# A change to a kernel

A Trainium2 kernel in raw Bass. Each change is traced through the code before it is run; then its result is given, and at the end why.

## The inputs

From the reference program:

~~~python
kernel_name = 'mk_perceiver_d1_seqx_r2_18a80c'
~~~

The reference program's inputs, by name, type and shape:

~~~text
x: float32 [4, 128, 512]
ctx_768: float32 [4, 2048, 384]
L0_xattn_Wq: float32 [512, 512]
L0_xattn_bq: float32 [512]
L0_xattn_Wk: float32 [384, 512]
L0_xattn_bk: float32 [512]
L0_xattn_Wv: float32 [384, 512]
L0_xattn_bv: float32 [512]
L0_attn_W_dq: float32 [512, 128]
L0_attn_W_uq: float32 [128, 512]
L0_attn_q_ln_g: float32 [128]
L0_attn_q_ln_b: float32 [128]
L0_attn_W_dkv: float32 [512, 128]
L0_attn_W_ukv: float32 [128, 1024]
L0_attn_kv_ln_g: float32 [128]
L0_attn_kv_ln_b: float32 [128]
L0_attn_W_o: float32 [512, 512]
L0_ffn_gate_w: float32 [16, 512]
L0_ffn_bias_e: float32 [16]
L0_ffn_up_w: float32 [16, 256, 512]
L0_ffn_down_w: float32 [16, 512, 256]
L0_ffn_shared_up: float32 [1024, 512]
L0_ffn_shared_down: float32 [512, 1024]
~~~

## The kernel

This version passes the check below. Parts that the changes do not touch are left out, as marked.

~~~python
from contextlib import ExitStack
import numpy as np
import concourse.bass as bass
from concourse import mybir
P = 128
F32 = mybir.dt.float32
F32R = mybir.dt.float32r
U8 = mybir.dt.uint8
ALU = mybir.AluOpType
ACT = mybir.ActivationFunctionType
AX = mybir.AxisListType
SHARED_BLOCKS = 4
def layer_program(nc, x, ctx_in, wq, wkT, wv, wd, wu, woT, experts, bq, bk, bv, gate, bias_e,
                  gammas_betas, out):
    NB, S, D = x.shape
    NKEY, TD = ctx_in.shape[1:]
    DC = D // P
    TC = TD // P
    CHUNK = 512
    KT = CHUNK // P
    NCH = NKEY // CHUNK
    G = NB * NCH
    HEADS = 16
    DH = D // HEADS
    ROWS = P // DH
    HT = HEADS // ROWS
    NX = experts.shape[0]
    NE = gate.shape[2]
    NSH = NX - NE
    IC = 2
    HALF = DC * IC * P
    T = NB * S
    GROUPS, PER, TOP_GROUPS, TOP_K, ROUTED_SCALE = 4, 4, 2, 4, 2.5
    EPS = 1e-5
    XSCALE = float(D) ** -0.5
    HSCALE = float(DH) ** -0.5
    RING = 7
    NW = 5
    W_Q, W_K, W_V, W_D, W_O = range(NW)
    assert S == P and HALF == IC * D and NE == GROUPS * PER and wd.shape[2] == 2 * P
    assert NB == 4 and HT == 4 and ROWS == 4 and NCH == KT == 4 and NSH == SHARED_BLOCKS
    with ExitStack() as es:
        def sb(name, shape, dt=F32):
            return es.enter_context(nc.sbuf_tensor(name, shape, dt))
        def at(name, shape, offset, dt=F32):
            return nc.alloc_sbuf_tensor_at(name, shape, dt, offset=offset)
        def f32(ap):
            return ap.bitcast(F32)
        def sem(name):
            return es.enter_context(nc.semaphore(name))
        ident = sb("ident", [P, P])
        upper = sb("upper", [P, P])
        lowest = sb("lowest", [P, 1])
        mhalf = sb("mhalf", [P, 2])
        earlier = sb("earlier", [P, NE, NE])
        bq_s = sb("bq_s", [P, DC])
        bk_s = sb("bk_s", [P, DC])
        bk2 = sb("bk2", [P, DC, 2], F32R)
        bv_s = sb("bv_s", [P, D])
        gate_s = sb("gate_s", [P, DC, NE])
        gate_h = sb("gate_h", [P, DC, NE], F32R)
        gate_l = sb("gate_l", [P, DC, NE], F32R)
        bias_s = sb("bias_s", [P, NE])
        gb_s = sb("gb_s", [P, 2, 2])
        res = sb("res", [P, NB, D])
        xn = sb("xn", [P, 2, D])
        xT_h = sb("xT_h", [P, DC, T], F32R)
        xT_l = sb("xT_l", [P, DC, T], F32R)
        raw = sb("raw", [P, 2, 2 * HALF])
        uw_at = -(-nc.sbuf_base // 32) * 32
        sb("uw_space", [P, 4 * HALF])
        UW = at("UW", [P, 4 * HALF], uw_at, F32R)
        DW = sb("DW", [P, 4 * HALF], F32R)
        wv_w = sb("wv_w", [P, 2, TC * D], F32R)
        qk_s = sb("qk_s", [P, 2, D])
        v_s = sb("v_s", [P, 2, D])
        hw = sb("hw", [P, 2, HEADS // ROWS * P])
        stats = sb("stats", [P, 3 * NB, 6])
        mv = sb("mv", [P, 3 * NB, 2])
        var = sb("var", [P, 3 * NB])
        rstd = sb("rstd", [P, 3 * NB])
        stats2 = sb("stats2", [P, NB, 2, 6])
        mv2 = sb("mv2", [P, NB, 2, 2])
        var2 = sb("var2", [P, NB, 2])
        rstd2 = sb("rstd2", [P, NB, 2])
        ccol = sb("ccol", [P, NB])
        xmax = sb("xmax", [P, G])
        xm = sb("xm", [P, NB])
        xnb = sb("xnb", [P, NB])
        xden = sb("xden", [P, G])
        xsum = sb("xsum", [P, NB])
        xrd = sb("xrd", [P, NB])
        hnb = sb("hnb", [P, NB, HEADS])
        hden = sb("hden", [P, NB, HEADS])
        hrd = sb("hrd", [P, NB, HEADS])
        wq_h, wq_l = UW[:, 0:2 * HALF], UW[:, 2 * HALF:4 * HALF]
        wk_h, wk_l = DW[:, 0:DC * TD], DW[:, DC * TD:2 * DC * TD]
        wu_s = at("wu_s", [P, 3 * D], uw_at)
        cf = at("cf", [P, 2, P], uw_at + 4 * 3 * D)
        hwT_first = at("hwT_first", [P, 2, HT * P], uw_at + 4 * 2 * HALF)
        onorm = at("onorm", [P, TD], uw_at + 4 * 3 * HALF)
        cqn = at("cqn", [P, 2 * P], uw_at + 4 * (3 * HALF + TD))
        oT_h, oT_l = DW[:, 2 * HALF:2 * HALF + TD], DW[:, 2 * HALF + TD:2 * HALF + 2 * TD]
        aT_first = DW[:, 2 * HALF + 2 * TD:3 * HALF + 2 * TD].rearrange("p (i t) -> p i t", i=2)
        masked = sb("masked", [P, HT * P], U8)
        wd_h, wd_l = DW[:, 0:HALF], DW[:, HALF:2 * HALF]
        u_w = [[UW[:, (2 * p + i) * HALF:(2 * p + i + 1) * HALF] for i in range(2)] for p in range(2)]
        d_w = [[DW[:, (2 * p + i) * HALF:(2 * p + i + 1) * HALF] for i in range(2)] for p in range(2)]
        start = -(-nc.sbuf_base // 32) * 32
        RING_B, CT_B, QK_B, S_B, WT_B = RING * KT * TD * 4, 4 * TC * CHUNK * 4, 2 * TC * T * 4, 2 * NKEY * 4, 2 * CHUNK * 4
        sb("arena", [P, (RING_B + CT_B + QK_B + S_B + WT_B) // 4])
        ring_at = start
        ct_at = ring_at + RING_B
        qk_at = ct_at + CT_B
        s_at = qk_at + QK_B
        wt_at = s_at + S_B
        ring = at("ring", [P, RING, KT, TD], ring_at)
        cT = at("cT", [P, 2, 2, TC, CHUNK], ct_at, F32R)
        qk_h = at("qk_h", [P, TC, T], qk_at, F32R)
        qk_l = at("qk_l", [P, TC, T], qk_at + TC * T * 4, F32R)
        sc = at("sc", [P, 2, NKEY], s_at)
        wT = at("wT", [P, 2, CHUNK], wt_at)
        qT_h = at("qT_h", [P, DC, T], s_at, F32R)
        qT_l = at("qT_l", [P, DC, T], s_at + DC * T * 4, F32R)
        wo_w = at("wo_w", [P, 2, DC * D], ct_at, F32R)
        hwT_last = at("hwT_last", [P, 2, HT * P], ring_at)
        aT_last = at("aT_last", [P, 2, HT * P], ring_at + 4096, F32R)
        def hwT(u):
            return (hwT_first if u < NB * ROWS // 2 else hwT_last)[:, u % 2, :]
        def aT(b, i):
            return (aT_first if b < NB // 2 else aT_last)[:, i, :]
        cwb = at("cwb", [P, NE, T], ring_at)
        act = at("act", [P, 2, IC, T], ring_at + 32768)
        gh = at("gh", [P, 2, IC, T], ct_at + 2 * DC * D * 4, F32R)
        gl = at("gl", [P, 2, IC, T], s_at + NB * D * 4, F32R)
        y = at("y", [P, NB, D], s_at)
        r_exp = at("r_exp", [P, NB, NE], qk_at)
        r_one = at("r_one", [P, NB, NE], qk_at + 256)
        r_sco = at("r_sco", [P, NB, NE], qk_at + 512)
        r_sc = at("r_sc", [P, NB, NE], qk_at + 768)
        r_pair = at("r_pair", [P, NB * GROUPS, 6], qk_at + 1024)
        r_gs = at("r_gs", [P, NB, GROUPS], qk_at + 1536)
        r_g1 = at("r_g1", [P, NB, GROUPS, GROUPS], qk_at + 1664)
        r_g2 = at("r_g2", [P, NB, GROUPS, GROUPS], qk_at + 1920)
        r_gr = at("r_gr", [P, NB, GROUPS], qk_at + 2176)
        r_gm = at("r_gm", [P, NB, GROUPS], qk_at + 2304)
        r_msk = at("r_msk", [P, NB, NE], qk_at + 2432)
        r_w = at("r_w", [P, NB, NE], qk_at + 2688)
        r_sum = at("r_sum", [P, NB], qk_at + 2944)
        cw = at("cw", [P, NB, NE], qk_at + 2976)
        cwT = at("cwT", [NE, T], qk_at + 3232)
        r_c1 = at("r_c1", [P, NB, NE, NE], s_at)
        r_c2 = at("r_c2", [P, NB, NE, NE], s_at + 4096)
        cw_dram = nc.dram_tensor("cw_dram", (NE, T), F32, kind="Internal").ap()
        bank = [es.enter_context(nc.psum_tensor(f"bank{i}", [P, 512], F32)) for i in range(8)]
        x_in, small_in = [sem(f"x_in{b}") for b in range(NB)], sem("small_in")
        raw_in = [sem("raw_in0"), sem("raw_in1")]
        ctx_at = [sem(f"ctx_in{i}") for i in range(RING)]
        consts = sem("consts")
        w_hi, w_lo, w_lo_pool = sem("w_hi"), sem("w_lo"), sem("w_lo_pool")
        LO_Q, LO_V, LO_D, LO_O = 1, 2, 3, 4
        u_hi, u_lo, d_hi, d_lo = sem("u_hi"), sem("u_lo"), sem("d_hi"), sem("d_lo")
        var_ok, rstd_ok, xn_ok, xT_mm, xhi_ok, xlo_ok = (sem(n) for n in ("var_ok", "rstd_ok", "xn_ok", "xT_mm", "xhi_ok", "xlo_ok"))
        small_ok, wu_in = sem("small_ok"), sem("wu_in")
        bv_ok = sem("bv_ok")
        q_mm, qhi_ok, qlo_ok, qk_mm, qkhi_ok, qklo_ok, c_mm, c_ok = (sem(n) for n in (
            "q_mm", "qhi_ok", "qlo_ok", "qk_mm", "qkhi_ok", "qklo_ok", "c_mm", "c_ok"))
        cT_mm, cThi_ok, cTlo_ok, s_mm, s_ok, xnb_ok, w_ok, wT_mm, wT_ok, o_mm, o_ok = (sem(n) for n in (
            "cT_mm", "cThi_ok", "cTlo_ok", "s_mm", "s_ok", "xnb_ok", "w_ok", "wT_mm", "wT_ok", "o_mm", "o_ok"))
        oT_mm, oThi_ok, oTlo_ok, att_mm, down_mm, var2_ok, rstd2_ok, cqn_ok, cqT_mm, cf_ok = (sem(n) for n in (
            "oT_mm", "oThi_ok", "oTlo_ok", "att_mm", "down_mm", "var2_ok", "rstd2_ok", "cqn_ok", "cqT_mm", "cf_ok"))
        qkv_mm, qkv_ok, hs_mm, hnb_ok, exp_ok, hrd_ok, hw_ok, hwT_mm, hwT_ok, a_mm, ahi_ok, alo_ok, wo_mm, x2_ok = (sem(n) for n in (
            "qkv_mm", "qkv_ok", "hs_mm", "hnb_ok", "exp_ok", "hrd_ok", "hw_ok", "hwT_mm", "hwT_ok", "a_mm", "ahi_ok", "alo_ok", "wo_mm", "x2_ok"))
        lg_mm, rexp_ok, cw_ok, cwT_mm, cwT_ok, cw_out = (sem(n) for n in ("lg_mm", "rexp_ok", "cw_ok", "cwT_mm", "cwT_ok", "cw_out"))
        CW_PARTS = (0, 2, 4, 8, NE)
        cwb_in = [sem(f"cwb_in{i}") for i in range(len(CW_PARTS) - 1)]
        up_mm, relu_ok, sq_ok, g_ok, acc_mm, y_mm, y_ok, y_out = (sem(n) for n in (
            "up_mm", "relu_ok", "sq_ok", "g_ok", "acc_mm", "y_mm", "y_ok", "y_out"))
        dve_link, pool_link = sem("dve_link"), sem("pool_link")
        IN_SLOT = (3, 2)
        NSMALL = 7
        PAIRS = (NX - 2 - NSH) // 2
        def tok(b):
            return slice(b * S, (b + 1) * S)
        LAG = 5
        POST = NCH - 1 + LAG + 1
        U_STEP = POST + 4
        UNITS = NB * ROWS
        WO_STEP = U_STEP + ROWS - 1 + 3
        STEPS = WO_STEP + NCH * (NB - 1) + 3
        B_S, B_W, B_O, B_POST, B_A = 2, 3, 4, 5, 7
        B_ACC, B_UP = (1, B_O, B_A, B_S), ((B_POST, 0), (6, B_W))
        def rows_bank(b):
            return 1 if b < NB // 2 else B_S
        FIRST = 2
        HT_TOK = T // 2
        UP_SPLIT, DOWN_SPLIT = (25, 26), (28, 30)
        UP_STEP = ((26, 27), (28, 28))
        DOWN_STEP = ((30, 31), (31, 32))
        def half_bank(e, h):
            return B_UP[e][0] if h else B_POST
        def half(h):
            return slice(h * HT_TOK, (h + 1) * HT_TOK)
        def t_bank(g, t):
            return (0, 1, 2 if g == 0 else 6 if g < U_STEP else 0)[t]
        def hs_bank(u):
            return 0 if u % 2 and U_STEP + u > G else 6
        def batch_at(step, first):
            b, r = divmod(step - first, NCH)
            return b if r == 0 and 0 <= b < NB else None
        def unit_at(step, lag):
            u = step - U_STEP - lag
            return u if 0 <= u < UNITS else None
        order = sorted([(POST + 1 + NCH * b, "middle", b) for b in range(NB)] +
                       [(WO_STEP + 1 + NCH * b, "last", b) for b in range(NB)])
# ... lines 216 to 218 left out
        def _(sp):
# ... lines 220 to 222 left out
            def load_chunk(g):
                b, c = divmod(g, NCH)
                if g >= RING:
                    sp.wait_ge(o_mm, g - RING + 1)
                src = ctx_in[b, c * CHUNK:(c + 1) * CHUNK, :].rearrange("(p k) t -> p k t", k=KT)
                sp.dma_start(ring[:, g % RING], src).then_inc(ctx_at[g % RING], 16)
            def load_item(n, src, cols):
                sp.dma_start(raw[:, n % 2, 0:cols], src.rearrange("p c n -> p (c n)")).then_inc(raw_in[n % 2], 16)
            sp.dma_start(bq_s[:], bq).then_inc(small_in, 16)
            sp.dma_start(bk_s[:], bk).then_inc(small_in, 16)
            sp.dma_start(bv_s[:], bv.partition_broadcast(P)).then_inc(small_in, 16)
            sp.dma_start(gate_s[:], gate).then_inc(small_in, 16)
            sp.dma_start(bias_s[:], bias_e.partition_broadcast(P)).then_inc(small_in, 16)
# ... lines 236 to 254 left out
            def load_expert(e, parity):
                sp.dma_start(raw[:, parity, :], experts[bass.ds(e, 1)].rearrange("e p n -> p (e n)")).then_inc(raw_in[parity], 16)
# ... lines 257 to 259 left out
            def load_next(e, parity):
                sp.wait_ge(u_lo, e + 1)
                sp.wait_ge(d_lo, e + 1)
                load_expert(e + 2, parity)
# ... lines 264 to 268 left out
            for i in range(len(CW_PARTS) - 1):
                part = slice(CW_PARTS[i], CW_PARTS[i + 1])
                sp.dma_start(cwb[:, part, :], cw_dram[part, :].partition_broadcast(P)).then_inc(cwb_in[i], 16)
                if i == 1:
# ... lines 273 to 281 left out
        def _(pool):
# ... lines 283 to 295 left out
            def inverse_root(n):
                pool.wait_ge(var_ok, n + 1)
                nc.gpsimd.tensor_tensor(rstd[:, n:n + 1], var[:, n:n + 1], mhalf[:, 0:1], ALU.pow).then_inc(rstd_ok, 1)
            for n in range(NB):
                inverse_root(n)
            pool.wait_ge(w_hi, W_Q + 1)
            nc.gpsimd.tensor_tensor(wq_l[:, 0:HALF], raw[:, 0, 0:HALF], f32(wq_h[:, 0:HALF]), ALU.subtract).then_inc(w_lo_pool, 1)
            pool.wait_ge(w_hi, W_K + 1)
            nc.gpsimd.tensor_tensor(wk_l, raw[:, 1, 0:DC * TD], f32(wk_h), ALU.subtract).then_inc(w_lo_pool, 1)
            pool.wait_ge(xn_ok, NB)
            pool.wait_ge(small_in, 16 * NSMALL)
            nc.gpsimd.tensor_tensor(res[:], res[:], bv_s[:].unsqueeze(1).to_broadcast([P, NB, D]), ALU.add).then_inc(bv_ok, 1)
            for step in range(1, STEPS):
                if (b := batch_at(step, POST + 1)) is not None:
                    inverse_root(norm_no["middle", b])
                if (b := batch_at(step, POST + 2)) is not None:
                    pool.wait_ge(var2_ok, b + 1)
                    nc.gpsimd.tensor_tensor(rstd2[:, b, :], var2[:, b, :], mhalf[:, 0:2], ALU.pow).then_inc(rstd2_ok, 1)
                if (u := unit_at(step, 1)) is not None:
                    b, r = divmod(u, ROWS)
                    pool.wait_ge(hrd_ok, u + 1)
                    w3 = hw[:, u % 2, :].rearrange("p (j k) -> p j k", j=HT)
                    rd = hrd[:, b, r * HT:(r + 1) * HT].unsqueeze(2).to_broadcast([P, HT, P])
                    nc.gpsimd.tensor_tensor(w3, w3, rd, ALU.mult).then_inc(hw_ok, 1)
                if (b := batch_at(step, WO_STEP)) is not None:
                    inverse_root(norm_no["last", b])
        @block.scalar
        def _(act_e):
            copy = nc.scalar.copy
            def item_hi(n, dst, cols):
                act_e.wait_ge(raw_in[n % 2], 16 * (n // 2 + 1))
                copy(dst, raw[:, n % 2, 0:cols]).then_inc(w_hi, 1)
            def up_hi(pair, p):
                act_e.wait_ge(raw_in[p], (pair + IN_SLOT[p] + 1) * 16)
                copy(u_w[p][0], raw[:, p, 0:HALF]).then_inc(u_hi, 1)
            def down_hi(e, p):
                copy(d_w[p][0], raw[:, p, HALF:2 * HALF]).then_inc(d_hi, 1)
            def rows_hi(n, b, src):
                act_e.wait_ge(xT_mm, n + 1)
                copy(xT_h[:, :, tok(b)], src[:, :].rearrange("p (c t) -> p c t", c=DC)).then_inc(xhi_ok, 1)
            def chunk_hi(g, t):
                act_e.wait_ge(cT_mm, TC * g + t + 1)
                if g >= 2 and t == 0:
                    act_e.wait_ge(s_mm, g - 1)
                copy(cT[:, g % 2, 0, t, :], bank[t_bank(g, t)][:]).then_inc(cThi_ok, 1)
            def squares(e, p):
                for m in range(IC):
                    act_e.wait_ge(up_mm, IC * e + m + 1)
                    nc.scalar.activation(act[:, p, m, :], bank[B_UP[p][m]][:], ACT.Relu).then_inc(relu_ok, 1)
                    act_e.wait_ge(relu_ok, IC * e + m + 1)
                    nc.scalar.activation(act[:, p, m, :], act[:, p, m, :], ACT.Square).then_inc(sq_ok, 1)
            def squares_half(e, h):
                k = FIRST * h + e + 1
                a = act[:, e, :, half(h)]
                act_e.wait_ge(up_mm, k)
                nc.scalar.activation(a, bank[half_bank(e, h)][:].rearrange("p (m t) -> p m t", m=IC), ACT.Relu).then_inc(relu_ok, 1)
                act_e.wait_ge(relu_ok, k)
                nc.scalar.activation(a, a, ACT.Square).then_inc(sq_ok, 1)
            item_hi(W_Q, wq_h, 2 * HALF)
            for b in range(NB):
                rows_hi(b, b, bank[4 + b])
            item_hi(W_K, wk_h, DC * TD)
            for t in range(TC):
                chunk_hi(0, t)
            act_e.wait_ge(small_in, 16 * NSMALL)
            for j in range(DC):
                act_e.wait_ge(q_mm, j + 1)
                nc.scalar.activation(qT_h[:, j, :], bank[4 + j][:], ACT.Identity, bias=bq_s[:, j:j + 1]).then_inc(qhi_ok, 1)
            for t in range(TC):
                act_e.wait_ge(qk_mm, t + 1)
                copy(qk_h[:, t, :], bank[4 + t][:]).then_inc(qkhi_ok, 1)
            def chunk_weights(b, c):
                act_e.wait_ge(xnb_ok, b + 1)
                w = sc[:, b % 2, c * CHUNK:(c + 1) * CHUNK]
                nc.scalar.activation(w, w, ACT.Exp, bias=xnb[:, b:b + 1], scale=XSCALE,
                                     accum_out=xden[:, NCH * b + c:NCH * b + c + 1]).then_inc(w_ok, 1)
            for step in range(1, STEPS):
                if (b := batch_at(step, WO_STEP)) is not None:
                    act_e.wait_ge(a_mm, ROWS * (b + 1))
                    copy(aT(b, 0), bank[B_A][:]).then_inc(ahi_ok, 1)
                if step < G:
                    chunk_hi(step, 0)
                    chunk_hi(step, 1)
                    if step < U_STEP:
                        chunk_hi(step, 2)
                g = step - LAG
                if 0 <= g < G:
                    act_e.wait_ge(wT_mm, g + 1)
                    if g >= 2:
                        act_e.wait_ge(o_mm, g - 1)
                    copy(wT[:, g % 2, :], bank[B_W][:]).then_inc(wT_ok, 1)
                if (b := batch_at(step, POST)) is not None:
                    act_e.wait_ge(oT_mm, b + 1)
                    copy(oT_h, bank[B_POST][:, 0:TD]).then_inc(oThi_ok, 1)
                if U_STEP <= step < G:
                    chunk_hi(step, 2)
                for c in range(1, NCH):
                    if (b := batch_at(step, NCH + c)) is not None:
                        chunk_weights(b, c)
                if step == 1:
                    item_hi(W_V, wv_w[:, 0, :], TC * D)
                if step == 2:
                    item_hi(W_D, wd_h, HALF)
                if (u := unit_at(step, 2)) is not None:
                    act_e.wait_ge(hwT_mm, u + 1)
                    if u >= 2:
                        act_e.wait_ge(a_mm, u - 1)
                    copy(hwT(u), bank[B_W][:]).then_inc(hwT_ok, 1)
                if (b := batch_at(step, POST + 3)) is not None:
                    for i in (1, 0):
                        act_e.wait_ge(qkv_mm, 3 * b + 2 - i)
                        nc.scalar.activation(qk_s[:, i, :], bank[(B_S, B_POST)[i]][:], ACT.Identity,
                                             scale=(HSCALE, 1.0)[i]).then_inc(qkv_ok, 1)
                if (b := batch_at(step, WO_STEP + 1)) is not None:
                    rows_hi(norm_no["last", b], b, bank[rows_bank(b)])
                if step == G + 1:
                    act_e.wait_ge(s_mm, G)
                    item_hi(W_O, wo_w[:, 0, :], DC * D)
                for e in range(FIRST):
                    if step == UP_STEP[e][1] + 1:
                        squares_half(e, 0)
                    if step == UP_SPLIT[e]:
                        up_hi(0, e)
                    if step == DOWN_SPLIT[e]:
                        down_hi(e, e)
                if (u := unit_at(step, 0)) is not None:
                    b, r = divmod(u, ROWS)
                    act_e.wait_ge(hnb_ok, u + 1)
                    if u >= 2:
                        act_e.wait_ge(hwT_mm, u - 1)
                    for j in range(HT):
                        i = r * HT + j
                        e = nc.scalar.activation(hw[:, u % 2, j * P:(j + 1) * P], bank[hs_bank(u)][:, j * P:(j + 1) * P],
                                                 ACT.Exp, bias=hnb[:, b, i:i + 1],
                                                 accum_out=hden[:, b, i:i + 1])
                    e.then_inc(exp_ok, 1)
                if (b := batch_at(step, POST + 1)) is not None:
                    rows_hi(norm_no["middle", b], b, bank[B_POST])
                if (b := batch_at(step, POST + 2)) is not None:
                    act_e.wait_ge(cqT_mm, b + 1)
                    act_e.wait_ge(qkv_mm, 3 * b)
                    for i in range(2):
                        last = nc.scalar.activation(cf[:, i, :], bank[B_POST][:, i * P:(i + 1) * P], ACT.Identity,
                                                    bias=gb_s[:, i, 1:2], scale=gb_s[:, i, 0:1])
                    last.then_inc(cf_ok, 1)
                if (b := batch_at(step, POST + 3)) is not None:
                    act_e.wait_ge(qkv_mm, 3 * b + 3)
                    copy(v_s[:, b % 2, :], bank[B_S][:]).then_inc(qkv_ok, 1)
                if (b := batch_at(step, NCH)) is not None:
                    chunk_weights(b, 0)
                if (b := batch_at(step, WO_STEP + 2)) is not None:
                    act_e.wait_ge(lg_mm, b + 1)
                    nc.scalar.activation(r_exp[:, b, :], bank[rows_bank(b)][:, 0:NE], ACT.Exp, scale=-1.0).then_inc(rexp_ok, 1)
            for e in range(NSH):
                if e < FIRST:
                    squares_half(e, 1)
                else:
                    squares(e, e % 2)
                up_hi(e // 2 + 1, e % 2)
# ... lines 455 to 469 left out
        def _(dve):
            V_ = nc.vector
            links = [0]
            def link(ins):
                links[0] += 1
                ins.then_inc(dve_link, 1)
                dve.wait_ge(dve_link, links[0])
            def item_lo(n, hi, lo, cols):
                dve.wait_ge(w_hi, n + 1)
                V_.tensor_tensor(lo, raw[:, n % 2, 0:cols], f32(hi), ALU.subtract).then_inc(w_lo, 1)
            def up_lo(e, p):
                dve.wait_ge(u_hi, e + 1)
                V_.tensor_tensor(u_w[p][1], raw[:, p, 0:HALF], f32(u_w[p][0]), ALU.subtract).then_inc(u_lo, 1)
            def down_lo(e, p):
                dve.wait_ge(d_hi, e + 1)
                V_.tensor_tensor(d_w[p][1], raw[:, p, HALF:2 * HALF], f32(d_w[p][0]), ALU.subtract).then_inc(d_lo, 1)
            def moments(n, b):
                link(V_.bn_stats(stats[:, n, :], res[:, b, :]))
                link(V_.bn_aggr(mv[:, n, :], stats[:, n, :]))
                V_.tensor_scalar(var[:, n:n + 1], mv[:, n, 1:2], EPS, None, ALU.add).then_inc(var_ok, 1)
            def normalise(n, b):
                if n >= 2:
                    dve.wait_ge(xT_mm, n - 1)
                dve.wait_ge(rstd_ok, n + 1)
                V_.tensor_scalar(xn[:, n % 2, :], res[:, b, :], mv[:, n, 0:1], rstd[:, n:n + 1],
                                 ALU.subtract, ALU.mult).then_inc(xn_ok, 1)
            def rows_lo(n, b, src):
                dve.wait_ge(xhi_ok, n + 1)
                V_.tensor_tensor(xT_l[:, :, tok(b)], src[:, :].rearrange("p (c t) -> p c t", c=DC),
                                 f32(xT_h[:, :, tok(b)]), ALU.subtract).then_inc(xlo_ok, 1)
            def mask_and_max(u, between=lambda: None):
                b, r = divmod(u, ROWS)
                s3 = bank[hs_bank(u)][:].rearrange("p (j k) -> p j k", j=HT)
                dve.wait_ge(hs_mm, u + 1)
                link(V_.scalar_tensor_tensor(out=masked[:].rearrange("p (j k) -> p j k", j=HT), in0=s3, scalar=0.0,
                                             in1=upper[:].unsqueeze(1).to_broadcast([P, HT, P]), op0=ALU.is_equal, op1=ALU.max))
                link(V_.copy_predicated(bank[hs_bank(u)][:], masked[:], lowest[:, 0:1].to_broadcast([P, HT * P])))
                between()
                V_.tensor_reduce(out=hnb[:, b, r * HT:(r + 1) * HT], in_=s3, op=ALU.max, axis=AX.X,
                                 negate=True).then_inc(hnb_ok, 1)
            def inverse_sums(u):
                b, r = divmod(u, ROWS)
                dve.wait_ge(exp_ok, u + 1)
                V_.reciprocal(hrd[:, b, r * HT:(r + 1) * HT], hden[:, b, r * HT:(r + 1) * HT]).then_inc(hrd_ok, 1)
            weighted, ghi_ok = sem("weighted"), sem("ghi_ok")
            def gated(e, p, routed):
                for m in range(IC):
                    k = IC * e + m + 1
                    dve.wait_ge(sq_ok, k)
                    a = act[:, p, m, :]
                    if routed:
                        V_.tensor_tensor(a, a, cwb[:, bass.ds(e - NSH, 1), :].rearrange("p e t -> p (e t)"), ALU.mult).then_inc(weighted, 1)
                        dve.wait_ge(weighted, k - IC * NSH)
                    V_.tensor_copy(gh[:, p, m, :], a).then_inc(ghi_ok, 1)
                    dve.wait_ge(ghi_ok, k)
                    V_.tensor_tensor(gl[:, p, m, :], a, f32(gh[:, p, m, :]), ALU.subtract).then_inc(g_ok, 1)
            def gated_half(e, h):
                k = FIRST * h + e + 1
                a = act[:, e, :, half(h)]
                dve.wait_ge(sq_ok, k)
                V_.tensor_copy(gh[:, e, :, half(h)], a).then_inc(ghi_ok, 1)
                dve.wait_ge(ghi_ok, k)
                V_.tensor_tensor(gl[:, e, :, half(h)], a, f32(gh[:, e, :, half(h)]), ALU.subtract).then_inc(g_ok, 1)
            def flat(t):
                return t[:].rearrange("p b e -> p (b e)")
            def ranks(dst, c1, c2, v, n):
                mine = v[:].unsqueeze(3).to_broadcast([P, NB, n, n])
                other = v[:].unsqueeze(2).to_broadcast([P, NB, n, n])
                V_.tensor_tensor(c1[:], other, mine, ALU.is_gt)
                link(V_.tensor_tensor(c2[:], other, mine, ALU.is_equal))
                link(V_.tensor_tensor(c2[:], c2[:], earlier[:, 0:n, 0:n].unsqueeze(1).to_broadcast([P, NB, n, n]), ALU.mult))
                link(V_.tensor_tensor(c1[:], c1[:], c2[:], ALU.add))
                link(V_.tensor_reduce(out=dst[:], in_=c1[:], op=ALU.add, axis=AX.X))
# ... lines 543 to 569 left out
            dve.wait_ge(w_hi, W_Q + 1)
            V_.tensor_tensor(wq_l[:, HALF:2 * HALF], raw[:, 0, HALF:2 * HALF], f32(wq_h[:, HALF:2 * HALF]),
                             ALU.subtract).then_inc(w_lo, 1)
            for b in range(NB):
                rows_lo(b, b, bank[4 + b])
            def chunk_lo(g, t):
                dve.wait_ge(cThi_ok, TC * g + t + 1)
                V_.tensor_tensor(cT[:, g % 2, 1, t, :], bank[t_bank(g, t)][:], f32(cT[:, g % 2, 0, t, :]),
                                 ALU.subtract).then_inc(cTlo_ok, 1)
# ... lines 579 to 596 left out
            for step in range(1, STEPS):
                if (b := batch_at(step, WO_STEP)) is not None:
                    dve.wait_ge(ahi_ok, b + 1)
                    V_.tensor_tensor(aT(b, 1), bank[B_A][:], f32(aT(b, 0)), ALU.subtract).then_inc(alo_ok, 1)
                if step < G:
                    chunk_lo(step, 0)
# ... lines 603 to 612 left out
                if (b := batch_at(step, POST)) is not None:
                    dve.wait_ge(oThi_ok, b + 1)
                    V_.tensor_tensor(oT_l, bank[B_POST][:, 0:TD], f32(oT_h), ALU.subtract).then_inc(oTlo_ok, 1)
                if (u := unit_at(step, 1)) is not None and step <= G + 1:
                    inverse_sums(u)
                b = batch_at(step, POST + 1)
                within = b is not None and G < step and unit_at(step, 0) is not None
                if (u := unit_at(step, 0)) is not None:
                    if within:
                        mask_and_max(u, lambda: normalise(norm_no["middle", b], b))
                    else:
                        mask_and_max(u)
                if (u := unit_at(step, 1)) is not None and step > G + 1 and u < UNITS - 1:
                    inverse_sums(u)
                if (b := batch_at(step, POST + 1)) is not None and not within:
                    normalise(norm_no["middle", b], b)
                g = step - 1
                if 0 <= g < G:
                    b, c = divmod(g, NCH)
                    dve.wait_ge(s_mm, g + 1)
                    if b >= 2:
# ... lines 634 to 644 left out
                if step == 2:
                    item_lo(W_D, wd_h, wd_l, HALF)
                if (b := batch_at(step, WO_STEP + 1)) is not None:
                    rows_lo(norm_no["last", b], b, bank[rows_bank(b)])
# ... lines 649 to 677 left out
                if step == G + 1:
                    item_lo(W_O, wo_w[:, 0, :], wo_w[:, 1, :], DC * D)
                if unit_at(step, 0) == UNITS - 1:
                    inverse_sums(UNITS - 1)
                for e in range(FIRST):
# ... lines 683 to 701 left out
            def routed_pair(i):
                for p in range(2):
                    e = i * 2 + NSH + p
                    dve.wait_ge(acc_mm, e - 1)
                    gated(e, p, True)
                    up_lo(e + 2, p)
                    down_lo(e + 1, 1 - p)
# ... lines 709 to 714 left out
            dve.wait_ge(acc_mm, NX - 3)
            gated(NX - 2, 0, True)
            down_lo(NX - 1, 1)
            dve.wait_ge(acc_mm, NX - 2)
            gated(NX - 1, 1, True)
            for b in range(NB):
                dve.wait_ge(y_mm, b + 1)
                V_.tensor_tensor(y[:, b, :], bank[B_ACC[b]][:], res[:, b, :], ALU.add).then_inc(y_ok, 1)
        @block.tensor
        def _(pe):
            mm = nc.tensor.matmul
            def split_mm(dst, a, b, start, stop):
                mm(dst, a[0], b[1], start=start, stop=False)
                mm(dst, a[0], b[0], start=False, stop=False)
                return mm(dst, a[1], b[0], start=False, stop=stop)
            def rows_T(n, dst):
                pe.wait_ge(xn_ok, n + 1)
                for c in range(DC):
                    last = nc.tensor.transpose(dst[:, c * P:(c + 1) * P], xn[:, n % 2, c * P:(c + 1) * P], ident[:])
                last.then_inc(xT_mm, 1)
# ... lines 735 to 737 left out
            def chunk_T(g, t):
                if t == 0:
                    pe.wait_ge(ctx_at[g % RING], 16 * (g // RING + 1))
                before = [TC * g_ + t_ for g_ in range(g + 1) for t_ in range(TC)
                          if TC * g_ + t_ < TC * g + t and t_bank(g_, t_) == t_bank(g, t)]
                if before:
                    pe.wait_ge(cTlo_ok, before[-1] + 1)
                elif t_bank(g, t) == 6:
                    pe.wait_ge(qklo_ok, TC)
                for k in range(KT):
                    last = nc.tensor.transpose(bank[t_bank(g, t)][:, k * P:(k + 1) * P], ring[:, g % RING, k, t * P:(t + 1) * P], ident[:])
                last.then_inc(cT_mm, 1)
# ... lines 750 to 770 left out
            for b in range(NB):
                for c in range(DC):
                    mm(bank[3][:, 2 * b:2 * b + 2], qT_h[:, c, tok(b)], bk2[:, c, :], start=c == 0, stop=False)
                    last = mm(bank[3][:, 2 * b:2 * b + 2], qT_l[:, c, tok(b)], bk2[:, c, :], start=False, stop=c == DC - 1)
            last.then_inc(c_mm, 1)
            def up(e, p, read=True):
                pe.wait_ge(u_lo, e + 1)
                for m in range(IC):
                    if read:
                        pe.wait_ge(relu_ok, IC * (e - 2) + m + 1)
                    for c in range(DC):
                        o = c * IC * P + m * P
                        last = split_mm(bank[B_UP[p][m]][:], (u_w[p][0][:, o:o + P], u_w[p][1][:, o:o + P]),
                                        (xT_h[:, c, :], xT_l[:, c, :]), c == 0, c == DC - 1)
                    last.then_inc(up_mm, 1)
            def down_tile(e, p, b, first=False, final=False):
                for m in range(IC):
                    o = m * D
                    last = split_mm(bank[B_ACC[b]][:], (gh[:, p, m, tok(b)], gl[:, p, m, tok(b)]),
                                    (d_w[p][0][:, o:o + D], d_w[p][1][:, o:o + D]), first and m == 0, final and m == IC - 1)
                return last
            def down(e, p, final=False):
                pe.wait_ge(d_lo, e + 1)
                pe.wait_ge(g_ok, IC * (e + 1))
                for b in range(NB):
                    last = down_tile(e, p, b, final=final)
                    if final:
                        last.then_inc(y_mm, 1)
                if not final:
                    last.then_inc(acc_mm, 1)
            def up_half(e, h, m):
                pe.wait_ge(u_lo, e + 1)
                for c in range(DC):
                    o = c * IC * P + m * P
                    last = split_mm(bank[half_bank(e, h)][:, m * HT_TOK:(m + 1) * HT_TOK],
                                    (u_w[e][0][:, o:o + P], u_w[e][1][:, o:o + P]),
                                    (xT_h[:, c, half(h)], xT_l[:, c, half(h)]), c == 0, c == DC - 1)
                if m == IC - 1:
                    last.then_inc(up_mm, 1)
            def first_experts(step):
                for e in range(FIRST):
                    for m in range(IC):
                        if step == UP_STEP[e][m]:
                            pe.wait_ge(xlo_ok, norm_no["last", 1] + 1)
                            if e == 0:
                                pe.wait_ge(qkv_ok, 3 * NB - 1)
                            else:
                                pe.wait_ge(relu_ok, e)
                            up_half(e, 0, m)
                    for b in range(2):
                        if step == DOWN_STEP[e][b]:
                            pe.wait_ge(d_lo, e + 1)
                            pe.wait_ge(g_ok, e + 1)
                            if e == 0:
                                pe.wait_ge(rexp_ok, 2)
                            down_tile(e, e, b, first=e == 0)
            def early(u):
                return u % ROWS != 0 and u >= ROWS + 2
            def unit_scores(u):
                b, r = divmod(u, ROWS)
                rows = slice(r * DH, (r + 1) * DH)
                pe.wait_ge(qkv_ok, 3 * b + 2)
                before = [v for v in range(u) if hs_bank(v) == hs_bank(u)]
                if before:
                    pe.wait_ge(exp_ok, before[-1] + 1)
                elif u > 0:
                    pe.wait_ge(cTlo_ok, TC * G)
                for j in range(HT):
                    o = slice(j * P, (j + 1) * P)
                    last = mm(bank[hs_bank(u)][:, o], qk_s[rows, 0, o], qk_s[rows, 1, o], start=True, stop=True)
                last.then_inc(hs_mm, 1)
            def unit_T(u, step):
                pe.wait_ge(hw_ok, u + 1)
                if step - LAG < G:
                    pe.wait_ge(wT_ok, step - LAG + 1)
                elif u >= 1:
                    pe.wait_ge(hwT_ok, u)
                for j in range(HT):
                    last = nc.tensor.transpose(bank[B_W][:, j * P:(j + 1) * P], hw[:, u % 2, j * P:(j + 1) * P], ident[:])
                last.then_inc(hwT_mm, 1)
            for step in range(1, STEPS):
                g = step
                if g < G:
                    chunk_T(g, 0)
                    chunk_T(g, 1)
                    if step < U_STEP:
                        chunk_T(g, 2)
                if (u := unit_at(step, 0)) is not None and not early(u):
                    unit_scores(u)
                g = step - LAG
                if 0 <= g < G:
                    b, c = divmod(g, NCH)
                    pe.wait_ge(w_ok, g + 1)
                    if (u := unit_at(step, 3)) is not None:
                        pe.wait_ge(hwT_ok, u + 1)
                    elif g >= 1:
# ... lines 867 to 879 left out
                if 0 <= g < G:
                    b = g // NCH
                    pe.wait_ge(cTlo_ok, TC * (g + 1))
                    if g == 0:
                        pe.wait_ge(c_ok, 1)
                        pe.wait_ge(qklo_ok, TC)
                    else:
                        pe.wait_ge(s_ok, g)
                    if (v := batch_at(step, POST + 4)) is not None:
# ... lines 889 to 893 left out
                if U_STEP <= step < G:
                    chunk_T(step, 2)
                if (u := unit_at(step, 2)) is not None and not G < step < G + LAG:
                    unit_T(u, step)
                if (b := batch_at(step, POST + 2)) is not None:
# ... lines 899 to 901 left out
                        o = c * 2 * P
                        last = split_mm(bank[B_POST][:, 0:2 * P], (xT_h[:, c, tok(b)], xT_l[:, c, tok(b)]),
                                        (wd_h[:, o:o + 2 * P], wd_l[:, o:o + 2 * P]), c == 0, c == DC - 1)
                    last.then_inc(down_mm, 1)
                if (b := batch_at(step, POST + 3)) is not None:
                    pe.wait_ge(cf_ok, b + 1)
                    pe.wait_ge(wu_in, 16)
                    for i in (1, 0):
                        if i == 0 and step <= G:
                            pe.wait_ge(s_ok, step)
                        elif i == 0:
                            pe.wait_ge(x2_ok, b - 1)
                        for j in range(HT):
                            last = mm(bank[(B_S, B_POST)[i]][:, j * P:(j + 1) * P], wu_s[:, i * D + j * P:i * D + (j + 1) * P],
                                      cf[:, i, :], start=True, stop=True)
                        last.then_inc(qkv_mm, 1)
                if (b := batch_at(step, WO_STEP + 1)) is not None:
                    if b == 1:
                        pe.wait_ge(rexp_ok, b)
                    elif b >= 2:
                        pe.wait_ge(x2_ok, b + 1)
                    rows_T(norm_no["last", b], bank[rows_bank(b)])
                if (b := batch_at(step, WO_STEP)) is not None:
                    pe.wait_ge(w_lo, LO_O)
                    pe.wait_ge(alo_ok, b + 1)
                    if b < NB - 1:
                        pe.wait_ge(qkv_ok, 3 * (b + 2))
                    else:
                        pe.wait_ge(rexp_ok, b)
                    for j in range(HT):
                        last = split_mm(bank[B_S][:], (aT(b, 0)[:, j * P:(j + 1) * P], aT(b, 1)[:, j * P:(j + 1) * P]),
                                        (wo_w[:, 0, j * D:(j + 1) * D], wo_w[:, 1, j * D:(j + 1) * D]), j == 0, j == HT - 1)
                    last.then_inc(wo_mm, 1)
                if (u := unit_at(step, -1)) is not None and early(u):
                    unit_scores(u)
                if (u := unit_at(step, 2)) is not None and G < step < G + LAG:
                    unit_T(u, step)
                g = step - LAG
                if 0 <= g < G:
                    b, c = divmod(g, NCH)
                    pe.wait_ge(wT_ok, g + 1)
                    if c == 0 and b >= 1:
                        pe.wait_ge(o_ok, b)
                    for k in range(KT):
                        last = mm(bank[B_O][:, 0:TD], wT[:, g % 2, k * P:(k + 1) * P], ring[:, g % RING, k, :],
                                  start=(c == 0 and k == 0), stop=(c == NCH - 1 and k == KT - 1))
                    last.then_inc(o_mm, 1)
                if step <= U_STEP + UNITS + 1:
                    first_experts(step)
                if (u := unit_at(step, 2)) is not None:
                    b, r = divmod(u, ROWS)
                    rows = slice(r * DH, (r + 1) * DH)
                    pe.wait_ge(hwT_ok, u + 1)
                    pe.wait_ge(qkv_ok, 3 * b + 3)
                    if r == 0 and b >= 1:
                        pe.wait_ge(alo_ok, b)
                    for j in range(HT):
                        h = j * ROWS + r
                        last = mm(bank[B_A][rows, j * P:(j + 1) * P], v_s[:, b % 2, h * DH:(h + 1) * DH],
                                  hwT(u)[:, j * P:(j + 1) * P], start=True, stop=True)
                    last.then_inc(a_mm, 1)
                if (b := batch_at(step, POST)) is not None:
                    pe.wait_ge(w_lo, LO_V)
                    pe.wait_ge(oTlo_ok, b + 1)
                    for t in range(TC):
                        last = split_mm(bank[B_POST][:], (oT_h[:, t * P:(t + 1) * P], oT_l[:, t * P:(t + 1) * P]),
                                        (wv_w[:, 0, t * D:(t + 1) * D], wv_w[:, 1, t * D:(t + 1) * D]), t == 0, t == TC - 1)
                    last.then_inc(att_mm, 1)
                if (b := batch_at(step, POST + 1)) is not None:
                    rows_T(norm_no["middle", b], bank[B_POST])
                if (b := batch_at(step, POST + 2)) is not None:
                    pe.wait_ge(cqn_ok, b + 1)
                    for i in range(2):
                        last = nc.tensor.transpose(bank[B_POST][:, i * P:(i + 1) * P], cqn[:, i * P:(i + 1) * P], ident[:])
                    last.then_inc(cqT_mm, 1)
                if (b := batch_at(step, POST + 3)) is not None:
                    pe.wait_ge(qkv_ok, 3 * b + 2)
                    mm(bank[B_S][:], cf[:, 1, :], wu_s[:, 2 * D:3 * D], start=True, stop=True).then_inc(qkv_mm, 1)
                if (b := batch_at(step, WO_STEP + 2)) is not None:
                    pe.wait_ge(xlo_ok, norm_no["last", b] + 1)
                    for c in range(DC):
                        last = split_mm(bank[rows_bank(b)][:, 0:NE], (xT_h[:, c, tok(b)], xT_l[:, c, tok(b)]),
                                        (gate_h[:, c, :], gate_l[:, c, :]), c == 0, c == DC - 1)
                    last.then_inc(lg_mm, 1)
                if step > U_STEP + UNITS + 1:
                    first_experts(step)
            for e in range(FIRST):
                pe.wait_ge(relu_ok, FIRST)
                for m in range(IC):
                    up_half(e, 1, m)
            pe.wait_ge(rexp_ok, NB)
            def down_half(e):
                pe.wait_ge(g_ok, FIRST + e + 1)
                for b in (2, 3):
                    last = down_tile(e, e, b, first=e == 0)
                last.then_inc(acc_mm, 1)
            down_half(0)
            pe.wait_ge(relu_ok, FIRST + 1)
            up(2, 0, read=False)
            down_half(1)
            pe.wait_ge(relu_ok, FIRST + 2)
            up(3, 1, read=False)
            pe.wait_ge(cw_ok, 1)
            pe.wait_ge(relu_ok, IC * 2 + 1)
            for b in range(NB):
                last = nc.tensor.transpose(bank[B_UP[0][0]][0:NE, tok(b)], cw[:, b, :], ident[:])
            last.then_inc(cwT_mm, 1)
            down(2, 0)
            pe.wait_ge(cwT_ok, 1)
# ... lines 1011 to 1018 left out
            down(NX - 2, 0)
            down(NX - 1, 1, final=True)
def kernel(**inputs):
    import concourse.bacc as bacc
    from concourse.bass_utils import run_bass_kernel_spmd
    a = {k: np.asarray(v) for k, v in inputs.items()}
    D = a["x"].shape[2]
    def rows(w):
        return w.reshape(-1, P, w.shape[1]).transpose(1, 0, 2)
    up_w, down_w = a["L0_ffn_up_w"], a["L0_ffn_down_w"]
    inner = up_w.shape[1]
# ... lines 1030 to 1037 left out
    arrays = {
        "x": a["x"],
        "ctx": a["ctx_768"],
        "wq": rows(a["L0_xattn_Wq"]),
        "wkT": rows(a["L0_xattn_Wk"].T),
        "wv": rows(a["L0_xattn_Wv"]),
        "wd": rows(np.concatenate([a["L0_attn_W_dq"], a["L0_attn_W_dkv"]], axis=1)),
        "wu": rows(np.concatenate([a["L0_attn_W_uq"], a["L0_attn_W_ukv"]], axis=1)),
        "woT": rows(a["L0_attn_W_o"].T),
        "experts": np.concatenate([ups, downs], axis=2),
        "bq": a["L0_xattn_bq"].reshape(-1, P).T,
        "bk": a["L0_xattn_bk"].reshape(-1, P).T,
        "bv": a["L0_xattn_bv"],
        "gate": rows(a["L0_ffn_gate_w"].T),
        "bias_e": a["L0_ffn_bias_e"],
        "gammas_betas": gb.reshape(P, 2, 2),
# ... lines 1054 to 1056 left out
    aps = [nc.dram_tensor(f"in_{k}", v.shape, mybir.dt.from_np(v.dtype), kind="ExternalInput").ap() for k, v in arrays.items()]
    out = nc.dram_tensor("out_y", a["x"].shape, F32, kind="ExternalOutput").ap()
    layer_program(nc, *aps, out)
    r = run_bass_kernel_spmd(nc, [{f"in_{k}": v for k, v in arrays.items()}], core_ids=[0])
    return r.results[0]["out_y"]
~~~

## The check

Each version is built for the chip and then run in the instruction-level simulator with its race detector on. The run must end, and the outputs must be finite and agree with the reference within bounds. A version can fail by a data race, a semaphore race, a deadlock, NaN or inf, wrong values, a read of memory that it has not written, or a refusal by the build. The simulator fills memory that was never written with NaN and refuses most reads of bytes that still belong to an earlier tile.

## Change 1, to the kernel above

~~~diff
--- before.py
+++ after.py
@@ -56,7 +56,6 @@
         bq_s = sb("bq_s", [P, DC])
         bk_s = sb("bk_s", [P, DC])
         bk2 = sb("bk2", [P, DC, 2], F32R)
-        bv_s = sb("bv_s", [P, D])
         gate_s = sb("gate_s", [P, DC, NE])
         gate_h = sb("gate_h", [P, DC, NE], F32R)
         gate_l = sb("gate_l", [P, DC, NE], F32R)
@@ -97,7 +96,7 @@
         wk_h, wk_l = DW[:, 0:DC * TD], DW[:, DC * TD:2 * DC * TD]
         wu_s = at("wu_s", [P, 3 * D], uw_at)
         cf = at("cf", [P, 2, P], uw_at + 4 * 3 * D)
-        hwT_first = at("hwT_first", [P, 2, HT * P], uw_at + 4 * 2 * HALF)
+        hwT_even = at("hwT_even", [P, 2, HT * P], uw_at + 4 * 2 * HALF)
         onorm = at("onorm", [P, TD], uw_at + 4 * 3 * HALF)
         cqn = at("cqn", [P, 2 * P], uw_at + 4 * (3 * HALF + TD))
         oT_h, oT_l = DW[:, 2 * HALF:2 * HALF + TD], DW[:, 2 * HALF + TD:2 * HALF + 2 * TD]
@@ -123,10 +122,13 @@
         qT_h = at("qT_h", [P, DC, T], s_at, F32R)
         qT_l = at("qT_l", [P, DC, T], s_at + DC * T * 4, F32R)
         wo_w = at("wo_w", [P, 2, DC * D], ct_at, F32R)
-        hwT_last = at("hwT_last", [P, 2, HT * P], ring_at)
         aT_last = at("aT_last", [P, 2, HT * P], ring_at + 4096, F32R)
+        odd_at = -(-nc.sbuf_base // 32) * 32
+        sb("odd_space", [P, 2 * HT * P])
+        bv_s = at("bv_s", [P, D], odd_at)
+        hwT_odd = at("hwT_odd", [P, 2, HT * P], odd_at)
         def hwT(u):
-            return (hwT_first if u < NB * ROWS // 2 else hwT_last)[:, u % 2, :]
+            return (hwT_even, hwT_odd)[u % 2][:, u % ROWS // 2, :]
         def aT(b, i):
             return (aT_first if b < NB // 2 else aT_last)[:, i, :]
         cwb = at("cwb", [P, NE, T], ring_at)
@@ -371,7 +373,7 @@
                                      accum_out=xden[:, NCH * b + c:NCH * b + c + 1]).then_inc(w_ok, 1)
             for step in range(1, STEPS):
                 if (b := batch_at(step, WO_STEP)) is not None:
-                    act_e.wait_ge(a_mm, ROWS * (b + 1))
+                    act_e.wait_ge(a_mm, b + 1)
                     copy(aT(b, 0), bank[B_A][:]).then_inc(ahi_ok, 1)
                 if step < G:
                     chunk_hi(step, 0)
@@ -398,8 +400,8 @@
                     item_hi(W_D, wd_h, HALF)
                 if (u := unit_at(step, 2)) is not None:
                     act_e.wait_ge(hwT_mm, u + 1)
-                    if u >= 2:
-                        act_e.wait_ge(a_mm, u - 1)
+                    if u >= ROWS:
+                        act_e.wait_ge(a_mm, u // ROWS)
                     copy(hwT(u), bank[B_W][:]).then_inc(hwT_ok, 1)
                 if (b := batch_at(step, POST + 3)) is not None:
                     for i in (1, 0):
@@ -948,17 +950,17 @@
                     last.then_inc(o_mm, 1)
                 if step <= U_STEP + UNITS + 1:
                     first_experts(step)
-                if (u := unit_at(step, 2)) is not None:
-                    b, r = divmod(u, ROWS)
-                    rows = slice(r * DH, (r + 1) * DH)
+                if (u := unit_at(step, 2)) is not None and u % ROWS == ROWS - 1:
+                    b = u // ROWS
                     pe.wait_ge(hwT_ok, u + 1)
                     pe.wait_ge(qkv_ok, 3 * b + 3)
-                    if r == 0 and b >= 1:
+                    if b >= 1:
                         pe.wait_ge(alo_ok, b)
                     for j in range(HT):
-                        h = j * ROWS + r
-                        last = mm(bank[B_A][rows, j * P:(j + 1) * P], v_s[:, b % 2, h * DH:(h + 1) * DH],
-                                  hwT(u)[:, j * P:(j + 1) * P], start=True, stop=True)
+                        for r in range(ROWS):
+                            h = j * ROWS + r
+                            last = mm(bank[B_A][r * DH:(r + 1) * DH, j * P:(j + 1) * P], v_s[:, b % 2, h * DH:(h + 1) * DH],
+                                      hwT(b * ROWS + r)[:, j * P:(j + 1) * P], start=True, stop=True)
                     last.then_inc(a_mm, 1)
                 if (b := batch_at(step, POST)) is not None:
                     pe.wait_ge(w_lo, LO_V)
~~~

### Trace

1. The hunks, in order.
 - a: drops the `bv_s` allocation of its own, 2048 bytes per partition.
 - b: `hwT_first` becomes `hwT_even`, at the same address `uw_at + 4 * 2 * HALF`.
 - c: drops `hwT_last` in the ring; adds `odd_space` of 4096 bytes, holding `bv_s` and `hwT_odd` at one address; `hwT(u)` now picks by parity, slot `u % ROWS // 2`, for all units.
 - d: the scalar wait before `copy(aT(b, 0), ...)` goes from `ROWS * (b + 1)` to `b + 1`.
 - e: the scalar wait before `copy(hwT(u), ...)` goes from `u - 1` to `u // ROWS`, for u >= 4.
 - f: PE runs the 16 value matmuls of a batch together at its last unit; `a_mm` rises once per batch.

2. Constants. ROWS = 4 gives DH = 32 and D = 512, so DC = 4 and HALF = 1024. Three `t_bank` entries give TC = 3 and TD = 384. NB = 4, T = 512, G = 16, POST = 9, U_STEP = 13, UNITS = 16, WO_STEP = 19, STEPS = 34.

3. Space. Bytes per partition before the change:
 - through `gb_s`: 512+512+4+8+1024+16+16+32+2048+768+64+16 = 5020;
 - `res` 8192, `xn` 4096, `xT` 16384, `raw` 16384, `uw_space` 16384, `DW` 16384, `wv_w` 12288, and `qk_s`, `v_s`, `hw` 12288 bring 107420;
 - the statistics through `rstd2` add 800, the `ccol` to `xrd` columns 208, the three `h` columns 768, `masked` 512, giving 109708;
 - the arena is 43008+24576+12288+16384+4096 = 100352, total 210060.
 The change adds 4096 and takes 2048: 212108. Rounding each small tensor to 32 bytes would add about 212, giving 212320. The Trainium skill's SBUF page gives 224 KiB less 16 KiB of descriptor scratch, 212992, approximately. On the printed allocations it fits with a few hundred bytes left.

4. Does `hwT_odd` overwrite `bv_s` too soon? `bv_s` covers slot 0 of `hwT_odd`, first written by the copy for u = 1 at step 16. That copy waits `hwT_mm` 2; PE's `unit_T(1)` waited `hw_ok` 2; the pool raises `hw_ok` from an instruction queued after its `res + bv_s`. Each core goes through its share in order, and the later completion needs all eight cores, so the read has ended. This closes.

5. Slots and counts. Within a batch u = 0, 1, 2, 3 go to even 0, odd 0, even 1, odd 1: four distinct slots. The copy for u = 4 at step 19 waits `a_mm` 1; PE raises that at step 18 (u = 3, lag 2). At u = 11 it waits 2, raised at step 22. At u = 15, step 30, it waits 3, raised at step 26. The `aT` copy of batch b at step 19+4b waits b+1, raised at step 18+4b. No cycle shows here.

6. Bank 7. The matmuls for r = 0..3 write partitions 32r to 32r+31, each a quadrant of its own, all with `start=True, stop=True`, so no open accumulation is lost. `alo_ok >= b` stands before them, so DVE has finished the previous batch. `v_s[:, b % 2]`: batch 2 writes slot 0 at step 20, and the scalar queue at step 19 already waited `a_mm` 1. Closed.

7. Who else owns the bytes of `hwT_even`? `UW` starts at `uw_at`. `hwT_even` covers bytes 8192 to 12287, floats 2048 to 3071. `u_w[1][0]` is `UW[:, 2 * HALF:3 * HALF]`, floats 2048 to 3071: exactly the same bytes. Before, `hwT_first` served only u < 8, whose last copy came at step 22, and later units went to the ring. Now even units to u = 14 use it, copied at step 29.

8. When is `u_w[1][0]` written? `UP_SPLIT = (25, 26)`, so at step 26 the scalar engine runs `up_hi(0, 1)`: `copy(u_w[p][0], raw[:, p, 0:HALF])`, whose only wait is `raw_in[1] >= 48`.
 In step 26 the scalar queue does: u = 11, wait `hwT_mm` 12, wait `a_mm` 2, copy `hwT(11)` and raise `hwT_ok` to 12; then `up_hi(0, 1)` right after. `squares_half` does not fall on 26, and `batch_at(26, WO_STEP)` is None.

9. What does PE read at that point? At step 26, u = 11 ends batch 2. PE waits `hwT_ok` 12, `qkv_ok` 9 and `alo_ok` 2, then its matmuls read `hwT(8)` and `hwT(10)`, both slots of `hwT_even`. The 12th `hwT_ok` that releases PE comes from the scalar instruction just ahead of `up_hi(0, 1)`.
 Could anything hold the scalar write until PE has read? That would need a wait that proves those reads complete, such as `a_mm` 3. The only scalar `a_mm` wait passed so far is for 2, and 3 is next asked for by u = 12 at step 27. Could `raw_in[1]` hold it? It counts DMA loads into `raw`; the expert loads' lines are left out (partly left out: kernel, routing). An order through it would need the load itself to wait for batch 2's `a_mm`, and no printed wait of SP does so. So the write of all 1024 floats runs beside PE's reads, unordered.

10. The damage afterwards. At step 27 the scalar engine copies `hwT(12)` into even slot 0, overwriting floats 0 to 511 of expert 1's high weights. `UP_STEP[1]` is (28, 28): PE's `up_half(1, 0, m)` then reads attention weights in place of them. At step 29 `hwT(14)` overwrites the other half, before `up_half(1, 1, m)` at the end. Nothing reloads `u_w[1][0]` for expert 1 between, so shared expert 1 would also give wrong numbers. DVE's `up_lo` read of the same bytes may race with the step 27 copy, but its call is left out.

11. Weighing. Space, `bv_s`, the counts and bank 7 hold on the printed lines. The clash of `hwT_even` with `u_w[1][0]` gives first an unordered scalar write against PE reads at step 26, which the race detector should meet before the run ends; the overwritten expert weights of step 10 come after it. Forecast: a data race on the UW bytes.

Verdict before the run: it fails with a data race (chance of passing: 3 in 100).

### Result

The version failed with a data race.

~~~text
RaceCondition: Single-core race (core 0)
READ(hwT_even_52) without proper synchronization with prior op WRITE(UW_49) which is Activation instruction #196, but this READ is only synchronized with Activation instructions through #195.
Prior Instruction I-689 : ACT TensorCopy wait:S[raw_in1]>=48 out=[dt.float32r@UW_49_set+2048:[[4096, 128], [1, 1024]]] in=[dt.float32@raw_set+2048:[[4096, 128], [1, 1024]]]  update:S[u_hi]++1
Current Instruction I-2918 :  PE Matmult wait:S[alo_ok]>=2 out=[dt.float32@bank7_set:[[512, 32], [1, 128]]] in=[dt.float32@hwT_even_52_set:[[1024, 128], [1, 128]], dt.float32@v_s_set:[[1024, 128], [1, 32]]] start_tensor_calc=True stop_tensor_calc=True tile_size=(128, 32) tile_position=(0, 0) 
~~~

## Trying a fix

Steps 7 to 9 found it: I-689, on `raw_in1` >= 48, is `up_hi(0, 1)` writing `UW_49` from byte offset 2048 of `raw`; I-2918, on `alo_ok` >= 2, is batch 2's first matmul, reading `hwT(8)`. Even units from 8 need bytes outside `UW`; the ring start, freed there by the change, fits.

~~~diff
--- before.py
+++ after.py
@@ -128,6 +128,8 @@
         bv_s = at("bv_s", [P, D], odd_at)
         hwT_odd = at("hwT_odd", [P, 2, HT * P], odd_at)
+        hwT_last = at("hwT_last", [P, 2, HT * P], ring_at)
         def hwT(u):
-            return (hwT_even, hwT_odd)[u % 2][:, u % ROWS // 2, :]
+            even = hwT_even if u < NB * ROWS // 2 else hwT_last
+            return (even, hwT_odd)[u % 2][:, u % ROWS // 2, :]
         def aT(b, i):
             return (aT_first if b < NB // 2 else aT_last)[:, i, :]
~~~

The copy for u = 8 at step 23 waits `a_mm` 2, so batch 1's reads of `hwT_even` precede `up_hi(0, 1)` on the scalar queue. PE's last ring read, `o_mm` 16 at step 20, precedes that `a_mm` too. `hwT_last` ends at `ring_at + 4096`, where `aT_last` begins, and takes no new space. Counts stay as they were. The risk is a left-out wait on `a_mm` still counting units, or a second race hidden by this one. Chance of passing: 88 in 100.

The patched version passed the check.

The run confirms the forecast: the race is gone and none shows behind it; the patched version was not run on a chip. The patch cures the fault and gives up one region for all even units. The try does not list `cwb`, which starts at `ring_at` as well; its loads come after the router, and some of the waits that order them are in left-out lines, so there the order rests on the passing run. The cause's "byte offset 2048 of `raw`" is false: the offset counts elements, so the source is `raw[:, 1, 0:HALF]`, 8192 bytes in.

## Why change 1 failed

The deciding rule comes from the code and the message: accesses to shared bytes by two engines, at least one of them a write, must be ordered by semaphores, directly or through a chain of waits. The Trainium skill's overview calls the engines independent, ordered only by semaphores, so a chip can be harmed too.

Before the change, `hwT_first` ended with u = 7, and the scalar wait for `a_mm` 8 before batch 1's `aT` copy, step 23, put its last read ahead of `up_hi`.

The trace in hindsight. The forecast was right. Steps 7 to 9 decided it: the byte overlap, the scalar order in step 26 and the missing `a_mm` 3.

Step 9 is false in "3 is next asked for by u = 12 at step 27": the `aT` copy of batch 2, earlier in step 27, already waits `a_mm` 3. Its "The only scalar `a_mm` wait passed so far is for 2" is also false: waits for 1 were passed earlier, at u = 4 to 7 and at the `aT` copy of batch 0, so 2 is the highest. The verdict is unaffected.

The result settles that no `raw_in` order protects the write, left open in step 9. Step 10's overwritten expert weights were not reached by the failing run; the patched version lacks that fault, since units 12 and 14 go to `hwT_last`. Step 10's `up_lo` race rested on left-out lines. The space sum recounts to 212108 bytes before rounding, and the build accepted it.

To carry over. When a change extends how long an aliased SBUF region is used, list every other view of those bytes, and check that the next write through another view is ordered after the last new read, and that no new write lands on data which another view has still to read.
